# A change to a kernel

A Trainium2 kernel in raw Bass. Each change is traced through the code before it is run; then its result is given, and at the end why.

## The inputs

From the reference program:

~~~python
kernel_name = 'mk_decoder_preln_d2_seqx_r8_7d42bb'
~~~

The reference program's inputs, by name, type and shape:

~~~text
x: float32 [2, 512, 128]
ctx_1024: float32 [2, 77, 128]
L0_attn_Wq: float32 [128, 128]
L0_attn_bq: float32 [128]
L0_attn_Wk: float32 [128, 128]
L0_attn_bk: float32 [128]
L0_attn_Wv: float32 [128, 128]
L0_attn_bv: float32 [128]
L0_attn_Wo: float32 [128, 128]
L0_attn_bo: float32 [128]
L0_attn_sample_idx: int32 [256]
L0_xattn_Wq: float32 [128, 128]
L0_xattn_bq: float32 [128]
L0_xattn_Wk: float32 [128, 128]
L0_xattn_bk: float32 [128]
L0_xattn_Wv: float32 [128, 128]
L0_xattn_bv: float32 [128]
L0_xattn_Wo: float32 [128, 128]
L0_xattn_bo: float32 [128]
L0_ffn_router_weight: float32 [16, 128]
L0_ffn_e_bias: float32 [16]
L0_ffn_gate_w: float32 [16, 64, 128]
L0_ffn_up_w: float32 [16, 64, 128]
L0_ffn_down_w: float32 [16, 128, 64]
L0_ffn_sh_gate_w: float32 [128, 128]
L0_ffn_sh_up_w: float32 [128, 128]
L0_ffn_sh_down_w: float32 [128, 128]
L1_attn_w_r: float32 [128, 128]
L1_attn_w_k: float32 [128, 128]
L1_attn_w_v: float32 [128, 128]
L1_attn_w_g: float32 [128, 128]
L1_attn_w_o: float32 [128, 128]
L1_attn_time_maa_k: float32 [128]
L1_attn_time_maa_v: float32 [128]
L1_attn_time_maa_r: float32 [128]
L1_attn_time_maa_g: float32 [128]
L1_attn_time_decay: float32 [16]
L1_attn_time_faaaa: float32 [16]
L1_attn_ln_g: float32 [128]
L1_attn_ln_b: float32 [128]
L1_xattn_W_q: float32 [128, 128]
L1_xattn_b_q: float32 [128]
L1_xattn_W_k: float32 [128, 128]
L1_xattn_b_k: float32 [128]
L1_xattn_W_v: float32 [128, 128]
L1_xattn_b_v: float32 [128]
L1_xattn_W_o: float32 [128, 128]
L1_xattn_b_o: float32 [128]
L1_ffn_router_w: float32 [4, 128]
L1_ffn_rn_g: float32 [128]
L1_ffn_rn_b: float32 [128]
L1_ffn_w1: float32 [4, 128, 256]
L1_ffn_ln_g: float32 [4, 256]
L1_ffn_ln_b: float32 [4, 256]
L1_ffn_w2: float32 [4, 256, 128]
L1_ffn_on_g: float32 [128]
L1_ffn_on_b: float32 [128]
~~~

## The kernel

This version passes the check below. Parts that the changes do not touch are left out, as marked.

~~~python
from contextlib import ExitStack
import concourse.bass as bass
from concourse import mybir
ALU = mybir.AluOpType
ACT = mybir.ActivationFunctionType
AXX = mybir.AxisListType.X
F32 = mybir.dt.float32
BF16 = mybir.dt.bfloat16
F32R = mybir.dt.float32r
I32 = mybir.dt.int32
U32 = mybir.dt.uint32
P = 128
D = 128
B, S = 2, 512
T = B * S
NT = T // P
CB = S // P
H, HD = 16, 8
NS = 256
TOPK = 31
SLOTS = 32
G = H // 4
NC = 77
NCP = NC + 1
HK = H * NC
NB = -(-HK // P)
VW = D + H
CW = 103
KP = 3 * CW
E, EG = 16, 4
NM = 9
FE, FH = 4, 256
NEG = -3.0e38
STRUCK = 2 * NEG / 3
ASCALE = HD ** -0.5
COLS = ["a_bq", "a_bk", "x0_bq", "x0_bk", "x1_bq", "x1_bk", "maa_k", "maa_v", "maa_r", "maa_g",
        "td", "rn_g", "rn_b", "hn_g", "hn_b"]
COL = {n: i for i, n in enumerate(COLS)}
NCOL = len(COLS) + 16
ROWS = ["a_bv", "a_bo", "x0_bv", "x0_bo", "x1_bv", "x1_bo", "on_g", "on_b"]
ROW = {n: i for i, n in enumerate(ROWS)}
WA = ["a_q", "a_k", "a_v", "a_o"]
WB = ["x0_q", "x0_k", "x0_v", "x0_o", "x1_q", "x1_k", "x1_v", "x1_o"]
WR = ["w_r", "w_k", "w_v", "w_g", "w_o"]
def build(nc, x, sidx, consts, small, selx, bdx, cols, rows, wa, wb, ctxt, wm, rw, wr, tdrow, urow, w1, w2, rwf, ebias, out):
    with ExitStack() as ctx:
        def sb(name, shape, dt=F32):
            return ctx.enter_context(nc.sbuf_tensor(name, shape, dt))
        made = {}
        def s(name):
            if name not in made:
                made[name] = ctx.enter_context(nc.semaphore(name))
            return made[name]
        ps = ctx.enter_context(nc.psum_tensor("ps", [P, 8, 512], F32))
# ... lines 55 to 72 left out
        w1_sb = wm_sb[:, 0:FE * FH]
        w2_sb = wm_sb[:, FE * FH:FE * FH + 8 * P]
        rw_sb = sb("rw_sb", [P, E + FE])
        eb_sb = sb("eb_sb", [P, E])
# ... lines 77 to 81 left out
        def col(n):
            return colsb[:, COL[n]:COL[n] + 1]
        def row(n):
            return rowsb[:, ROW[n] * P:(ROW[n] + 1) * P]
        def w(n):
            for names, t in ((WA, wa_sb), (WB, wb_sb), (WR, wr_sb)):
                if n in names:
                    i = names.index(n)
                    return t[:, i * P:(i + 1) * P]
# ... lines 91 to 93 left out
        KT = sb("KT", [P, B, S])
# ... lines 95 to 98 left out
        QT = big[:, 7168:8192].rearrange("p (b n) -> p b n", b=B)
# ... lines 100 to 104 left out
        def sb2(name, shape):
            with nc.sbuf_tensor(name + "_f", shape, F32) as plain:
                pass
            return plain, sb(name, shape, F32R)
# ... lines 109 to 113 left out
        QH, QL, KH, KL = range(4)
# ... lines 115 to 130 left out
        lamc = sb("lamc", [P, 4])
        def xchunk(c, src):
            return src[:, c // CB, (c % CB) * P:(c % CB + 1) * P]
        def xnchunk(c):
            return xnT[:, c // CB, 1 + (c % CB) * P:1 + (c % CB + 1) * P]
# ... lines 136 to 138 left out
        PRE_ORDER = [(l, kind) for l in range(2) for kind in ("k", 0, 1)]
        KEYS_AT, PRE_AT, QROWS_AT = (1, 9, 17), (2, 6, 10, 14, 18, 22), (26, 29)
# ... lines 141 to 143 left out
        OH = bd[:, :].rearrange("p (c n) -> p c n", c=NT)
        OHT = big[:, 4096:8192].rearrange("p (c n) -> p c n", c=NT)
# ... lines 146 to 156 left out
        MT = attnT[0:32, :, :]
# ... lines 158 to 173 left out
        NPT = 12
        PTx = [aux[:, i * S:(i + 1) * S] for i in range(8)] + [big[:, 4096 + i * S:4096 + (i + 1) * S] for i in range(4)]
        rsx = big[:, 6144:6656]
        NAT_BANK = ((0, 2, 6, 0, 2, 6, 0, 2), (6, 4, 6, 4, 6, 4, 6, 4))
        MAX_BANK = (4, 7)
        MASK_PARTS = ((0, 0, 0, 103, 0), (1, 0, 103, 128, 0), (1, 25, 0, 78, 1), (2, 0, 78, 128, 1), (2, 50, 0, 53, 2))
        V_BANK, SUM_BANK, OUT_BANK = (4, 6), (5, 7), (5, 4)
# ... lines 181 to 193 left out
        GU_BANK = ((0, 2), (1, 3), (6, 7))
        W_BANK = (1, 3, 0, 2)
# ... lines 196 to 202 left out
        GT = aux[:, 2048:3072].rearrange("p (b n) -> p b n", b=B)
# ... lines 204 to 216 left out
        hn = [hn[0][:, c, :] for c in range(CB)] + [hn[1 + c // 2][:, c % 2, :] for c in range(CB)]
        hidT = big[:, 4096:8192].rearrange("p (k n) -> p k n", k=8)
        otm = aux[:, 1024:2048].rearrange("p (c n) -> p c n", c=NT)
        HB = (0, 2, 6)
        fsm = sb("fsm", [P, NT, FE])
        fw = sb("fw", [P, NT, FE])
        f1 = sb("f1", [P, NT])
        f2 = sb("f2", [P, NT])
# ... lines 225 to 232 left out
        def _(sp):
            for b in range(B):
                sp.dma_start(x_tm[:, b * CB:(b + 1) * CB, :], x_v[:, b * CB:(b + 1) * CB, :]).then_inc(s(f"x_in{b}"), 16)
                if b == 0:
                    sp.dma_start(cst[:, :], consts).then_inc(s("in_first"), 16)
                    sp.dma_start(sidx_i, sidx).then_inc(s("in_first"), 16)
                    sp.dma_start(sm[:, :], small).then_inc(s("in_first"), 16)
            sp.dma_start(wa_sb[:, :], wa).then_inc(s("in_attn"), 16)
            sp.dma_start(colsb[:, :], cols).then_inc(s("in_attn"), 16)
            sp.dma_start(rowsb[:, :], rows).then_inc(s("in_attn"), 16)
            sp.dma_start(ctxT[:, :, :], ctxt).then_inc(s("in_ctx"), 16)
            sp.dma_start(wb_sb[:, :], wb).then_inc(s("in_ctx"), 16)
            for c, r0, p0, p1, n in MASK_PARTS:
                sp.dma_start(headsum[r0:r0 + p1 - p0, c, :], bdx[p0:p1, n, 0:32]).then_inc(s("in_ctx"), 16)
            sp.dma_start(tdr[:, :], tdrow).then_inc(s("in_ctx"), 16)
            sp.dma_start(ur[:, :], urow).then_inc(s("in_ctx"), 16)
            sp.dma_start(rw_sb[:, 0:E], rw).then_inc(s("in_moe"), 16)
            sp.dma_start(eb_sb[:, :], ebias).then_inc(s("in_moe"), 16)
            sp.dma_start(wm_sb[:, :], wm).then_inc(s("in_moe"), 16)
            sp.dma_start(wr_sb[:, :], wr).then_inc(s("in_last"), 16)
            sp.dma_start(rw_sb[:, E:E + FE], rwf).then_inc(s("in_last"), 16)
            sp.wait_ge(s("x_up"), NT)
            sp.dma_start(sel_sb, selx).then_inc(s("in_sel"), 16)
            for b in range(B):
                sp.wait_ge(s(f"dn_ps{b}"), NM)
            sp.dma_start(w1_sb, w1).then_inc(s("in_late"), 16)
            sp.dma_start(w2_sb, w2).then_inc(s("in_late"), 16)
            for b in range(B):
                sp.wait_ge(s("final"), b + 1)
                sp.dma_start(out_v[:, b * CB:(b + 1) * CB, :], otm[:, b * CB:(b + 1) * CB, :]).then_inc(s("stored"), 16)
            sp.wait_ge(s("stored"), 16 * B)
        def wait_x(eng, k, c):
            if k == 0:
                eng.wait_ge(s(f"x_in{c // CB}"), 16)
            else:
                eng.wait_ge(s("x_up"), NT * (k - 1) + c + 1)
        @block.tensor
        def _(pe):
            mm, tr = nc.tensor.matmul, nc.tensor.transpose
            def keep_warm(n, bank):
                for _ in range(n):
                    mm(ps[:, bank, :], const16[:, 0:P], const16[:, 0:512], start=True, stop=True)
            def turn_batch(k, b, bank):
                for j in range(CB):
                    pe.wait_ge(s("xn"), NT * k + CB * b + j + 1)
                    i = tr(ps[:, bank, j * P:(j + 1) * P], xn_tm[:, CB * b + j, :], ident)
                i.then_inc(s("xnT_ps"), 1)
            def ln_transpose(k, sem="xn", out_sem="xnT_ps", bank=6):
                for b in range(B):
                    for j in range(CB):
                        pe.wait_ge(s(sem), NT * k + CB * b + j + 1)
                        i = tr(ps[:, bank + b, j * P:(j + 1) * P], xn_tm[:, CB * b + j, :], ident)
                    i.then_inc(s(out_sem), 1)
            pe.wait_ge(s("filled"), 1)
            keep_warm(24, 0)
            pe.wait_ge(s("in_first"), 16 * 3)
            ln_transpose(0)
# ... lines 290 to 308 left out
            def pre_groups():
                for i, (l, kind) in enumerate(PRE_ORDER):
                    if i:
                        pe.wait_ge(s("pre"), i)
                    if kind == "k":
                        r = mm(ps[:, 6, 0:B * NCP], w(f"x{l}_k"), ctxT[:, :, :].rearrange("p b n -> p (b n)"),
                               start=True, stop=True)
                    else:
                        pe.wait_ge(s("ctxrep"), 1)
                        for c in range(3):
# ... lines 319 to 323 left out
            def a_pack(m):
                b, g = m // G, m % G
                mm(ps[:, 6, :], sel4[:, QH, g * P:(g + 1) * P], Qh[:, b, :], start=True, stop=False)
                mm(ps[:, 6, :], sel4[:, QL, g * P:(g + 1) * P], Ql[:, b, :], start=False, stop=True).then_inc(s("a_pk_ps"), 1)
            def q_rows(b):
                for j in range(CB):
                    i = mm(ps[:, 6, j * P:(j + 1) * P], xnchunk(CB * b + j), w("a_q"), start=True, stop=True)
                i.then_inc(s("a_qt_ps"), 1)
            def a_keys(m):
                b, gg = m // 2, m % 2
                if m:
                    pe.wait_ge(s("a_bd"), 2 * m)
                for g in (2 * gg, 2 * gg + 1):
                    o = ps[:, 7, (g % 2) * NS:(g % 2 + 1) * NS]
                    mm(o, sel4[:, KH, g * P:(g + 1) * P], Ksh[:, b, :], start=True, stop=False)
                    i = mm(o, sel4[:, KL, g * P:(g + 1) * P], Ksl[:, b, :], start=False, stop=True)
                i.then_inc(s("a_kp_ps"), 1)
# ... lines 341 to 348 left out
            for n in range(B * G * CB):
# ... lines 350 to 375 left out
                elif n in QROWS_AT:
                    b = QROWS_AT.index(n)
                    if b == 0:
                        pe.wait_ge(s("a_qp"), B * G)
                        pe.wait_ge(s("pre"), 6)
                    else:
                        pe.wait_ge(s("a_qtl"), b)
                    q_rows(b)
# ... lines 384 to 410 left out
            NG = B * G
            for n in range(NG + 3):
                if n < NG:
                    b, g = n // G, n % G
                    pe.wait_ge(s("qbd"), b + 1)
                    pe.wait_ge(s("a_exp"), n - 1) if n >= 2 else pe.wait_ge(s("oh"), B)
                    mm(ps[:, n % 2, :], Qbd[:, b, 4 * g:4 * g + 4, :].rearrange("p h n -> p (h n)"), KT[:, b, :],
                       start=True, stop=True).then_inc(s("ag_ps"), 1)
                m = n - 1
                if 0 <= m < NG:
                    b, g = m // G, m % G
                    pe.wait_ge(s("a_exp"), m + 1)
                    pe.wait_ge(s("pta"), m - 1) if m >= 2 else pe.wait_ge(s("qbd"), B)
                    for c in range(CB):
                        i = tr(ps[:, 2 + m % 2, c * P:(c + 1) * P], Pa[:, m % 2, c * P:(c + 1) * P], ident)
                    i.then_inc(s("pta_ps"), 1)
                m = n - 2
                if 0 <= m < NG:
                    b, g = m // G, m % G
                    pe.wait_ge(s("pta"), m + 1)
                    pe.wait_ge(s("dg"), m - 1) if m >= 2 else pe.wait_ge(s("qbd"), B)
                    for c in range(CB):
                        i = mm(ps[:, 4 + m % 2, 0:32], PTa[:, m % 2, c * P:(c + 1) * P],
# ... lines 434 to 448 left out
            def context(l, k):
                L = f"x{l}"
                keep_warm(8, 2)
                ln_transpose(k)
                keep_warm(3, 2)
                for b in range(B):
                    pe.wait_ge(s("xnT"), 2 * k + b + 1)
# ... lines 456 to 459 left out
                def natural(b, r):
# ... lines 461 to 469 left out
                    elif r == 1:
                        pe.wait_ge(s("x_mneg"), 2 * l + 1)
                    else:
                        pe.wait_ge(s("x_mx"), done + r - 1)
                    for v in range(2):
# ... lines 475 to 477 left out
                def max_transpose(b, j):
                    pe.wait_ge(s("x_mx"), 16 * l + (2 * j + 2 if b == 0 else 16))
                    i = tr(ps[:, MAX_BANK[b], j * P:(j + 1) * P], mxp[:, b, j, :], ident)
                    if j == CB - 1:
                        i.then_inc(s("x_mt_ps"), 1)
                def scores(b, c, g):
                    n, rows, cols = 12 * b + 4 * c + g, slice(32 * g, 32 * g + 32), slice(c * CW, (c + 1) * CW)
                    if n < 4:
                        pe.wait_ge(s("x_mx"), 16 * l + 8)
                    else:
                        pe.wait_ge(s("x_exp"), 24 * l + n - 3)
                    if c == 0 and g == 0:
                        pe.wait_ge(s("x_mneg"), 2 * l + b + 1)
                    mm(ps[0:CW, g, :], Kbd[rows, l, b, cols], QTx[rows, b, :], start=True, stop=False)
                    mm(ps[0:CW, g, :], indT[rows, cols], mneg[rows, b, :], start=False, stop=True).then_inc(s("x_st_ps"), 1)
# ... lines 493 to 507 left out
                def output_half(b, h):
                    pe.wait_ge(s("x_at"), 4 * l + 2 * b + (2 if b == 0 else h + 1))
                    for j in (2 * h, 2 * h + 1):
                        i = mm(ps[:, OUT_BANK[b], j * P:(j + 1) * P], attnT[:, b, j * P:(j + 1) * P], w(f"{L}_o"),
                               start=True, stop=True)
                    i.then_inc(s("x_op_ps"), 1)
# ... lines 514 to 543 left out
            def moe_pair(n):
                return n % 2 if n < 5 else (2, 1, 0)[(n - 5) % 3]
            def gate_up(n):
                b, i = n // NM, n % NM
                g, u = GU_BANK[moe_pair(n)]
                pe.wait_ge(s("xnT"), 2 * 2 + b + 1 if n < 5 else 2 * 2 + 2)
                if n >= 6:
                    pe.wait_ge(s("m_h1"), n - 2)
                elif n in (2, 3, 4):
                    pe.wait_ge(s("m_h1"), n - 1)
                mm(ps[:, g, :], wm_sb[:, i * P:(i + 1) * P], xnT[:, b, 1:S + 1], start=True,
                   stop=True).then_inc(s("g_ps"), 1)
                mm(ps[:, u, :], wm_sb[:, (NM + i) * P:(NM + i + 1) * P], xnT[:, b, 1:S + 1], start=True,
                   stop=True).then_inc(s("u_ps"), 1)
            def expand(m):
                q, v, b = m % 4, m // 4 % 2, m // 8
                pe.wait_ge(s("combT"), b + 1)
                if m < 4:
                    pe.wait_ge(s("m_h1"), 16 + m // 2)
                else:
                    pe.wait_ge(s("m_h2"), m - 3)
                rows = slice(32 * q, 32 * q + E)
                mm(ps[:, W_BANK[q], :], pairsel[rows, v * P:(v + 1) * P], combT[rows, b, :], start=True,
                   stop=True).then_inc(s("w_ps"), 1)
            def down(b, i):
                n = NM * b + i
                if i < NM - 1:
                    pe.wait_ge(s("m_h2"), b * (NM - 1) + i + 1)
                else:
                    pe.wait_ge(s("m_h1"), NM * B)
                for c in range(CB):
                    r = mm(ps[:, 6 + b, c * P:(c + 1) * P], hs[n][:, c * P:(c + 1) * P],
                           wm_sb[:, (2 * NM + i) * P:(2 * NM + i + 1) * P], start=(i == NM - 1 and c == 0),
                           stop=(i == NM - 2), skip_group_check=True)
                r.then_inc(s(f"dn_ps{b}"), 1)
            keep_warm(6, 2)
            output_half(1, 0)
            turn_batch(2, 0, 3)
# ... lines 582 to 621 left out
            for i in range(3, 8):
                down(1, i)
            keep_warm(8, 4)
            pe.wait_ge(s("x_up"), 3 * NT)
            ln_transpose(3)
            keep_warm(3, 4)
            pe.wait_ge(s("in_last"), 16 * 2)
            def r_project_r(b):
                pe.wait_ge(s("mix"), 4 * b + 2)
                if b:
                    pe.wait_ge(s("rbd"), 2)
                    pe.wait_ge(s("r_kv"), 1)
                mm(ps[:, 4, :], w("w_r"), mixes[:, 2, b, :], start=True, stop=True).then_inc(s("r_pj_ps"), 1)
            def r_project_k(b):
                pe.wait_ge(s("mix"), 4 * b + 3)
                if b:
                    pe.wait_ge(s("r_kv"), 2)
                mm(ps[:, (5, 7)[b], :], w("w_k"), mixes[:, 0, b, :], start=True, stop=True).then_inc(s("r_pj_ps"), 1)
            def r_project_rows(b):
                if b:
                    pe.wait_ge(s("rbd"), 4)
                    pe.wait_ge(s("r_kv"), 3)
                else:
                    pe.wait_ge(s("xnT"), 8)
                for j in range(CB):
# ... lines 647 to 654 left out
            def r_project_g(b):
                pe.wait_ge(s("mix_g"), b + 1)
                if b:
                    pe.wait_ge(s("r_g"), 1)
                else:
                    pe.wait_ge(s("r_kv"), 4)
                mm(ps[:, 4, :], w("w_g"), mixes[:, 3, b, :], start=True, stop=True).then_inc(s("r_gp_ps"), 1)
            def r_scores(c):
                b, ts = c // CB, slice((c % CB) * P, (c % CB + 1) * P)
                pe.wait_ge(s("rbd"), 2 * b + (c % CB) // 2 + 1)
                pe.wait_ge(s("r_kt"), b + 1)
                for q in range(4):
                    rows = slice(32 * q, 32 * q + 32)
                    if c >= 1:
                        pe.wait_ge(s("r_p"), 4 * (c - 1) + q + 1)
                    mm(ps[:, q, :], KTr[rows, b, ts], Rbd[rows, b, :, ts], start=True, stop=True).then_inc(s("r_s_ps"), 1)
            def r_state(c):
                if c % CB < CB - 1:
                    pe.wait_ge(s("r_kv"), 2 * (c // CB) + 2)
                    pe.wait_ge(s("r_vt"), c // CB + 1)
                    if c >= 1:
                        pe.wait_ge(s("um"), c - c // CB)
                    mm(ps[:, 5, 0:P], Ktm[:, c, :], V_tm[:, c, :], start=True, stop=True).then_inc(s("u_st_ps"), 1)
# ... lines 678 to 692 left out
            def r_mean(b):
                pe.wait_ge(s("r_y"), b + 1)
                mm(ps[:, 6 + b, :], bdiag, yc[:, b, :], start=True, stop=True).then_inc(s("r_mean_ps"), 1)
            def r_variance(b):
                pe.wait_ge(s("r_sq"), b + 1)
                for j in range(CB):
                    i = mm(ps[:, 6 + b, j * H:(j + 1) * H], sq[:, b, j * P:(j + 1) * P], hmask, start=True, stop=True)
                i.then_inc(s("r_var_ps"), 1)
            def r_spread(b):
                pe.wait_ge(s("r_rs"), b + 1)
                for j in range(CB):
                    i = mm(ps[:, 6 + b, j * P:(j + 1) * P], gx[b][:, j * P:(j + 1) * P],
                           ident, start=True, stop=True)
                i.then_inc(s("r_sp_ps"), 1)
            def r_output(b):
                pe.wait_ge(s("r_yg"), b + 1)
                pe.wait_ge(s("r_g"), B)
                pe.wait_ge(s("um"), B * (CB - 1))
                for c in range(CB * b, CB * b + CB):
                    i = mm(ps[:, 4 + b, (c % CB) * P:(c % CB + 1) * P], xchunk(c, yc), w("w_o"), start=True, stop=True)
                i.then_inc(s("r_op_ps"), 1)
            r_project_r(0)
            r_project_k(0)
            r_project_rows(0)
            for c in range(NT + 1):
                if c < NT:
                    r_scores(c)
                if c == 0:
                    r_project_r(1)
                    r_project_k(1)
                if c >= 1:
                    r_out(c - 1)
                if c == 1:
                    r_project_rows(1)
                if c in (2, 3):
                    r_project_g(c - 2)
                if c < NT:
                    r_state(c)
                if c == CB + 1:
                    r_mean(0)
                if c == CB + 2:
                    r_variance(0)
            r_spread(0)
            r_mean(1)
            r_variance(1)
            r_output(0)
            r_spread(1)
            r_output(1)
            output_half = context(1, 4)
            def f_hidden(c):
                pe.wait_ge(s("xnT"), 2 * 5 + c // CB + 1)
                if c >= 3:
                    pe.wait_ge(s("f_hn"), 3 * (c - 2))
                    pe.wait_ge(s("f_hv"), c - 2)
                for v in range(2):
                    i = mm(ps[:, HB[c % 3] + v, :], xnchunk(c), w1_sb[:, v * 512:(v + 1) * 512], start=True, stop=True)
                i.then_inc(s("f_h_ps"), 1)
            def f_turn(b, qs):
                pe.wait_ge(s("f_hn"), 3 * CB * (b + 1))
                pe.wait_ge(s("f_hv"), CB * (b + 1))
                for q in qs:
                    r = 8 * b + q
                    if r == 0:
                        pe.wait_ge(s("fsub"), 1)
                    if r >= 2:
                        pe.wait_ge(s("f_hT"), r - 1)
                    for j in range(CB):
                        i = tr(ps[:, 4 + r % 2, j * P:(j + 1) * P], hn[CB * b + j][:, q * P:(q + 1) * P], ident)
                    i.then_inc(s("f_hT_ps"), 1)
            def f_down(b):
                pe.wait_ge(s("f_hT"), 8 * (b + 1))
                for j in range(CB):
                    c = CB * b + j
                    if c == 0:
                        pe.wait_ge(s("f_hn"), 3 * 6)
                        pe.wait_ge(s("f_hv"), 6)
                    if c >= 2:
                        pe.wait_ge(s("f_cmb"), c - 1)
                    for e in range(FE):
                        for v in range(2):
                            i = mm(ps[:, 6 + c % 2, e * P:(e + 1) * P], hidT[:, 2 * e + v, j * P:(j + 1) * P],
                                   w2_sb[:, (2 * e + v) * P:(2 * e + v + 1) * P], start=(v == 0), stop=(v == 1))
                    i.then_inc(s("f_o_ps"), 1)
            keep_warm(6, 2)
            output_half(1, 0)
            turn_batch(5, 0, 3)
            pe.wait_ge(s("in_late"), 16 * 2)
            f_hidden(0)
            output_half(1, 1)
            f_hidden(1)
            f_hidden(2)
            turn_batch(5, 1, 5)
            f_hidden(3)
            pe.wait_ge(s("rwgb"), 2)
            pe.wait_ge(s("xnT"), 2 * 5 + 2)
            for c in range(NT):
                mm(ps[:, 4, c * FE:(c + 1) * FE], xnchunk(c), rwgb[:, 0:FE], start=True, stop=True)
            mm(ps[:, 4, NT * FE:(NT + 1) * FE], ones, rwgb[:, FE:2 * FE], start=True, stop=True).then_inc(s("fl_ps"), 1)
            f_hidden(4)
            f_turn(0, range(2))
            f_hidden(5)
            f_turn(0, range(2, 4))
            f_hidden(6)
            f_turn(0, range(4, 6))
            f_hidden(7)
            f_turn(0, range(6, 8))
            f_down(0)
            f_turn(1, range(8))
            f_down(1)
        @block.scalar
        def _(act):
            A = nc.scalar.activation
            def copy_batch(k, b, bank):
                act.wait_ge(s("xnT_ps"), 2 * k + b + 1)
                A(xnT[:, b, 1:S + 1], ps[:, bank, :], ACT.Copy).then_inc(s("xnT"), 1)
            def ln_copy(k):
                for b in range(B):
                    if k == 0 and b == 0:
                        act.wait_ge(s("filled"), 2)
                    act.wait_ge(s("xnT_ps"), 2 * k + b + 1)
                    A(xnT[:, b, 1:S + 1], ps[:, 6 + b, :], ACT.Copy).then_inc(s("xnT"), 1)
            ln_copy(0)
            for b in range(B):
                act.wait_ge(s("xsamp_ps"), b + 1)
                A(xsamp[:, b, :], ps[:, b, 0:NS], ACT.Copy).then_inc(s("xsamp"), 1)
            act.wait_ge(s("in_attn"), 16 * 3)
            for b in range(B):
                act.wait_ge(s("ks_ps"), b + 1)
                A(KsT[:, b, :], ps[:, 2 + b, 0:NS], ACT.Identity, bias=col("a_bk")).then_inc(s("ks"), 1)
            for b in range(B):
                act.wait_ge(s("ks"), b + 1)
                A(Ksh[:, b, :], KsT[:, b, :], ACT.Copy).then_inc(s("ksh"), 1)
            for b in range(B):
                act.wait_ge(s("a_q_ps"), b + 1)
                A(QT[:, b, :], ps[:, 4 + b, :], ACT.Identity, bias=col("a_bq")).then_inc(s("a_q"), 1)
                act.wait_ge(s("a_q"), b + 1)
                A(Qh[:, b, :], QT[:, b, :], ACT.Copy).then_inc(s("a_qh"), 1)
            act.wait_ge(s("in_first"), 16 * 3)
            def key_blocks(m):
                act.wait_ge(s("a_kp_ps"), m + 1)
                for v in range(2):
                    u = 2 * m + v
                    if u >= 4:
                        act.wait_ge(s("as_ps"), CB * (u - 3))
                    for j in range(4):
                        i = A(bda[:, u % 4, j, :], ps[:, 7, v * NS:(v + 1) * NS], ACT.Copy, scale=quad[:, j:j + 1])
                    i.then_inc(s("a_bd"), 1)
            def query_rows(m):
                act.wait_ge(s("a_pk_ps"), m + 1)
                A(Qp[:, m % G, (m // G) * S:(m // G + 1) * S], ps[:, 6, :], ACT.Copy).then_inc(s("a_qp"), 1)
            key_blocks(0)
            query_rows(0)
            for b in range(B):
                act.wait_ge(s("a_k_ps"), b + 1)
                A(KT[:, b, :], ps[:, b, :], ACT.Identity, bias=col("a_bk")).then_inc(s("a_k"), 1)
            def pre_copies():
                for i, (l, kind) in enumerate(PRE_ORDER):
                    act.wait_ge(s("pre_ps"), i + 1)
                    if kind == "k":
                        act.wait_ge(s("bkm"), 2)
                        src = ps[:, 6, 0:B * NCP].rearrange("p (b n) -> p b n", b=B)[:, :, 0:NC]
                        for j in range(4):
                            r = A(Kbd[:, l, :, j * NC:(j + 1) * NC], src, ACT.Identity, scale=gm[:, j:j + 1], bias=bkm[:, l, j:j + 1])
                    else:
                        r = A(Vst[0:CW, l, kind, :, :], ps[0:CW, 6, 0:3 * P].rearrange("p (c n) -> p c n", c=3), ACT.Copy)
                    r.then_inc(s("pre"), 1)
                    yield
            pre = pre_copies()
            for n in range(B * G * CB):
                m = n // CB
                if n % 4 == 0 and m + 1 < B * G:
                    query_rows(m + 1)
                elif n in KEYS_AT:
                    key_blocks(1 + KEYS_AT.index(n))
                elif n in PRE_AT:
                    next(pre)
                elif n in QROWS_AT:
                    b = QROWS_AT.index(n)
                    act.wait_ge(s("a_qt_ps"), b + 1)
# ... lines 872 to 905 left out
            def context(l, k):
                L = f"x{l}"
# ... lines 908 to 911 left out
                def negative_max(b):
                    act.wait_ge(s("x_mt_ps"), 2 * l + b + 1)
                    A(mneg[:, b, :], ps[:, MAX_BANK[b], :], ACT.Copy, scale=-1.0).then_inc(s("x_mneg"), 1)
# ... lines 915 to 930 left out
            def silu(n):
                act.wait_ge(s("g_ps"), n + 1)
                g = GU_BANK[n % 2 if n < 5 else (2, 1, 0)[(n - 5) % 3]][0]
                A(hs[n], ps[:, g, :], ACT.Silu).then_inc(s("m_silu"), 1)
            copy_batch(2, 0, 3)
# ... lines 936 to 949 left out
            def r_blocks(b, h):
                ts = slice(h * 256, (h + 1) * 256)
                act.wait_ge(s("r_pj_ps"), 4 * b + 1)
                for j in range(4):
                    i = A(Rbd[:, b, j, ts], ps[:, 4, ts], ACT.Copy, scale=gm[:, j:j + 1])
                i.then_inc(s("rbd"), 1)
            def r_keys(b):
                act.wait_ge(s("r_pj_ps"), 4 * b + 2)
                A(KTr[:, b, :], ps[:, (5, 7)[b], :], ACT.Copy).then_inc(s("r_kt"), 1)
            def r_values(b):
                act.wait_ge(s("r_pj_ps"), 4 * b + 4)
                A(V_tm[:, CB * b:CB * b + CB, :], ps[:, (6, 7)[b], :].rearrange("p (c d) -> p c d", c=CB),
                  ACT.Copy).then_inc(s("r_vt"), 1)
            def r_gates(b):
                act.wait_ge(s("r_gp_ps"), b + 1)
                A(GT[:, b, :], ps[:, 4, :], ACT.Silu).then_inc(s("r_g"), 1)
            def r_sum(b):
                act.wait_ge(s("y_ps"), 4 * CB * (b + 1))
                A(yc[:, b, :], ps[:, 6 + b, :], ACT.Copy).then_inc(s("r_y"), 1)
            def r_deviation(b):
                act.wait_ge(s("r_var"), b + 1)
                A(gn[:, b, :], gv[:, b, :], ACT.Sqrt).then_inc(s("r_sd"), 1)
# ... lines 972 to 992 left out
            def f_norm(c):
                act.wait_ge(s("f_st"), c + 1)
                for e in range(FE - 1):
                    if e == 2:
                        act.wait_ge(s("f_hv"), c + 1)
                    A(hn[c][:, e * FH:(e + 1) * FH], ps[:, HB[c % 3] + e // 2, (e % 2) * FH:(e % 2 + 1) * FH],
                      ACT.Identity, scale=frs[:, c, e:e + 1], bias=fnm[:, c, e:e + 1]).then_inc(s("f_hn"), 1)
            def f_relu(b, q):
                act.wait_ge(s("f_hT_ps"), 8 * b + q + 1)
                if b == 1 and q == 0:
                    act.wait_ge(s("f_o_ps"), CB)
                A(hidT[:, q, :], ps[:, 4 + (8 * b + q) % 2, :], ACT.Relu, scale=colsb[:, len(COLS) + q:len(COLS) + q + 1],
                  bias=colsb[:, len(COLS) + 8 + q:len(COLS) + 9 + q]).then_inc(s("f_hT"), 1)
            f_norm(0)
            f_norm(1)
# ... lines 1008 to 1018 left out
        def _(dve):
            V = nc.vector
            chain = [0]
            def link(ins):
                chain[0] += 1
                ins.then_inc(s("dve_chain"), 1)
                dve.wait_ge(s("dve_chain"), chain[0])
            def ln_stats(k, b):
                cs = range(CB * b, CB * b + CB)
                for c in cs:
                    wait_x(dve, k, c)
                    i = V.bn_stats(st[:, c, :], x_tm[:, c, :])
                link(i)
                for c in cs:
                    i = V.bn_aggr(mv[:, c, :], st[:, c, :])
                link(i)
                V.tensor_scalar(veps[:, CB * b:CB * b + CB], mv[:, CB * b:CB * b + CB, 1], 1e-5, None,
                                ALU.add).then_inc(s("veps"), 1)
            def ln_norm(k, b):
                dve.wait_ge(s("rstd"), 2 * k + b + 1)
                for c in range(CB * b, CB * b + CB):
                    V.tensor_scalar(xn_tm[:, c, :], x_tm[:, c, :], mv[:, c, 0:1], rstd[:, c:c + 1],
                                    ALU.subtract, ALU.mult).then_inc(s("xn"), 1)
            def add_residual(bank, b, sem, ops):
                dve.wait_ge(s(ops), b + 1)
                cs = slice(CB * b, CB * b + CB)
                V.tensor_tensor(x_tm[:, cs, :], ps[:, bank, :].rearrange("p (c d) -> p c d", c=CB), x_tm[:, cs, :],
                                ALU.add).then_inc(s(sem), CB)
# ... lines 1047 to 1092 left out
            for r in range(4):
# ... lines 1094 to 1097 left out
                if r == 3:
                    link(i)
                else:
                    link(V.match_replace(nxt, v, cur, NEG))
            link(V.tensor_copy(idxf[:, :], idx[:, :]))
# ... lines 1103 to 1115 left out
            def place(n):
                V.tensor_scalar(OHT[:, n, :], iota_row, idxcol[:, n:n + 1], None, ALU.is_equal).then_inc(s("oht"), 1)
# ... lines 1118 to 1147 left out
            def context(l, xbk, after):
                def take_max(b, r):
                    j, u = r // 2, r % 2
                    bank = NAT_BANK[b][r]
                    dve.wait_ge(s("x_s_ps"), 2 * (16 * l + 8 * b + r + 1))
                    V.tensor_reduce(mxp[:, b, j, 64 * u:64 * u + 64:HD].rearrange("p (v h) -> p v h", v=2),
                                    ps[:, bank:bank + 2, 0:4 * NC].rearrange("p v (h n) -> p v h n", n=NC),
                                    AXX, ALU.max).then_inc(s("x_mx"), 1)
                def normalise(b, halves):
                    dve.wait_ge(s("x_sum"), 24 * l + 12 * b + 12)
                    for h in halves:
                        half_of = slice(h * 256, h * 256 + 256)
                        src, r = ps[:, SUM_BANK[b], half_of], rsx[:, half_of]
                        if l == 0:
                            link(V.tensor_scalar(r, src, 1e-9, None, ALU.add))
                            src = r
                        link(V.reciprocal(r, src))
                        if h == 0:
                            dve.wait_ge(s("x_pv"), 24 * l + 12 * b + 12)
                        V.tensor_tensor(attnT[:, b, half_of], ps[:, V_BANK[b], half_of], r, ALU.mult).then_inc(s("x_at"), 1)
                def add_output(b):
                    dve.wait_ge(s("x_op_ps"), 4 * l + 2 * b + 2)
                    dve.wait_ge(s("xb"), xbk + b + 1)
                    cs = slice(CB * b, CB * b + CB)
                    V.tensor_tensor(x_tm[:, cs, :], ps[:, OUT_BANK[b], :].rearrange("p (c d) -> p c d", c=CB), x_tm[:, cs, :],
                                    ALU.add).then_inc(s("x_up"), CB)
# ... lines 1174 to 1184 left out
            def product(n):
                u = GU_BANK[n % 2 if n < 5 else (2, 1, 0)[(n - 5) % 3]][1]
                dve.wait_ge(s("m_silu"), n + 1)
                dve.wait_ge(s("u_ps"), n + 1)
                V.tensor_tensor(hs[n], hs[n], ps[:, u, :], ALU.mult).then_inc(s("m_h1"), 1)
# ... lines 1190 to 1205 left out
            def r4(i):
                return rt[:, :, 4 * i:4 * i + 4]
# ... lines 1208 to 1218 left out
            def rank_of(vals, cnt, dst, before, t1, t2):
                me = vals.unsqueeze(3).broadcast_to([P, NT, cnt, cnt])
                other = vals.unsqueeze(2).broadcast_to([P, NT, cnt, cnt])
                bm = before.unsqueeze(1).broadcast_to([P, NT, cnt, cnt])
                V.tensor_tensor(t1, other, me, ALU.is_gt)
                link(V.tensor_tensor(t2, other, me, ALU.is_equal))
                link(V.tensor_tensor(t2, t2, bm, ALU.mult))
                link(V.tensor_tensor(t1, t1, t2, ALU.add))
                link(V.reduce_sum(dst, t1, AXX))
# ... lines 1228 to 1257 left out
            def add_bonus(h):
                V.scalar_tensor_tensor(out=Wtab[:, h, :], in0=ident, scalar=ur[:, h:h + 1], in1=Wtab[:, h, :],
                                       op0=ALU.mult, op1=ALU.add)
# ... lines 1261 to 1281 left out
            def r_decay_queries(b):
                dve.wait_ge(s("rbd"), 2 * b + 2)
                V.tensor_tensor(Rw[:, b, :].rearrange("p (c t) -> p c t", c=CB), ps[:, 4, :].rearrange("p (c t) -> p c t", c=CB),
                                rpow[:, :].unsqueeze(1).broadcast_to([P, CB, P]), ALU.mult).then_inc(s("r_kv"), 1)
            def r_decay_keys(b):
                dve.wait_ge(s("r_pj_ps"), 4 * b + 3)
                V.tensor_tensor(Ktm[:, CB * b:CB * b + CB, :], ps[:, (7, 4)[b], :].rearrange("p (c d) -> p c d", c=CB),
                                kpow[:, :].unsqueeze(1).broadcast_to([P, CB, D]), ALU.mult).then_inc(s("r_kv"), 1)
# ... lines 1290 to 1292 left out
            def r_centre(b):
                dve.wait_ge(s("r_mean_ps"), b + 1)
                V.scalar_tensor_tensor(out=yc[:, b, :], in0=ps[:, 6 + b, :], scalar=-1.0 / HD, in1=yc[:, b, :],
                                       op0=ALU.mult, op1=ALU.add).then_inc(s("r_yc"), 1)
                dve.wait_ge(s("r_yc"), b + 1)
                V.tensor_tensor(sq[:, b, :], yc[:, b, :], yc[:, b, :], ALU.mult).then_inc(s("r_sq"), 1)
            def r_variance(b):
                dve.wait_ge(s("r_var_ps"), b + 1)
                V.tensor_scalar(gv[:, b, :], ps[:, 6 + b, 0:CB * H], 1.0 / HD, 64e-5, ALU.mult, ALU.add).then_inc(s("r_var"), 1)
            def r_scale(b):
                r, t = gy[:, b, :], gn[:, b, :]
                dve.wait_ge(s("r_sd"), b + 1)
                link(V.reciprocal(r, t))
                link(V.tensor_tensor(t, r, gv[:, b, :], ALU.mult))
                link(V.scalar_tensor_tensor(out=t, in0=t, scalar=-0.5, in1=r, op0=ALU.mult, op1=ALU.mult))
                wide = [P, CB * H, HD]
                V.scalar_tensor_tensor(out=gx[b].rearrange("p (g d) -> p g d", d=HD), in0=t.unsqueeze(2).broadcast_to(wide),
                                       scalar=1.5, in1=r.unsqueeze(2).broadcast_to(wide), op0=ALU.add,
                                       op1=ALU.mult).then_inc(s("r_rs"), 1)
            def r_gate(b):
                y = yc[:, b, :]
                dve.wait_ge(s("r_sp_ps"), b + 1)
                link(V.tensor_tensor(y, y, ps[:, 6 + b, :], ALU.mult))
                link(V.tensor_scalar(y, y, col("hn_g"), col("hn_b"), ALU.mult, ALU.add))
                V.tensor_tensor(y, y, GT[:, b, :], ALU.mult).then_inc(s("r_yg"), 1)
            for m in range(NT):
# ... lines 1319 to 1325 left out
                if j < CB - 1:
# ... lines 1327 to 1334 left out
                    if j == 0:
                        V.tensor_copy(St[:, k % 2, :], Um[:, :]).then_inc(s("state"), 1)
                    else:
                        dve.wait_ge(s("state"), k)
                        V.scalar_tensor_tensor(out=St[:, k % 2, :], in0=St[:, (k - 1) % 2, :], scalar=w128, in1=Um[:, :],
# ... lines 1340 to 1353 left out
            def add_recurrence(b):
                dve.wait_ge(s("r_op_ps"), b + 1)
                cs = slice(CB * b, CB * b + CB)
                V.tensor_tensor(x_tm[:, cs, :], ps[:, 4 + b, :].rearrange("p (c d) -> p c d", c=CB), x_tm[:, cs, :],
                                ALU.add).then_inc(s("x_up"), CB)
# ... lines 1359 to 1368 left out
            def f_stats(c):
                dve.wait_ge(s("f_h_ps"), c + 1)
                for e in range(FE):
                    i = V.bn_stats(fst[:, e, :], ps[:, HB[c % 3] + e // 2, (e % 2) * FH:(e % 2 + 1) * FH])
                link(i)
                for e in range(FE):
                    i = V.bn_aggr(fmv[:, c, e, :], fst[:, e, :])
                link(i)
                V.tensor_scalar(fve[:, c, :], fmv[:, c, :, 1], 1e-5, None, ALU.add).then_inc(s("f_ve"), 1)
            def f_shift(c):
                dve.wait_ge(s("f_rs"), c + 1)
                V.scalar_tensor_tensor(out=fnm[:, c, :], in0=fmv[:, c, :, 0], scalar=-1.0, in1=frs[:, c, :],
                                       op0=ALU.mult, op1=ALU.mult).then_inc(s("f_st"), 1)
                e = FE - 1
                V.tensor_scalar(hn[c][:, e * FH:(e + 1) * FH], ps[:, HB[c % 3] + 1, FH:2 * FH], fmv[:, c, e, 0:1],
                                frs[:, c, e:e + 1], ALU.subtract, ALU.mult).then_inc(s("f_hv"), 1)
            def f_combine(c):
                dve.wait_ge(s("f_o_ps"), c + 1)
                bank = ps[:, 6 + c % 2, :]
                link(V.tensor_scalar(otm[:, c, :], bank[:, 0:P], fw[:, c, 0:1], None, ALU.mult))
                for e in range(1, FE):
                    i = V.scalar_tensor_tensor(out=otm[:, c, :], in0=bank[:, e * P:(e + 1) * P], scalar=fw[:, c, e:e + 1],
                                               in1=otm[:, c, :], op0=ALU.mult, op1=ALU.add)
                    if e < FE - 1:
                        link(i)
                i.then_inc(s("f_cmb"), 1)
            f_stats(0)
            ln_norm(5, 1)
            f_stats(1)
            f_shift(0)
            link(V.tensor_tensor(f2[:, :], rstd[:, :], rstd[:, :], ALU.mult))
            link(V.tensor_tensor(f2[:, :], f2[:, :], mv[:, :, 1], ALU.mult))
            V.tensor_scalar(f2[:, :], f2[:, :], 1e-5, None, ALU.add).then_inc(s("f_v2"), 1)
            f_stats(2)
            f_shift(1)
            f_shift(2)
            dve.wait_ge(s("fl_ps"), 1)
            dve.wait_ge(s("f_r2"), 1)
            raw = ps[:, 4, 0:NT * FE].rearrange("p (c e) -> p c e", e=FE)
            link(V.tensor_tensor(lg[:, :, :], raw, f2[:, :].unsqueeze(2).broadcast_to([P, NT, FE]), ALU.mult))
            link(V.tensor_tensor(lg[:, :, :], lg[:, :, :], ps[:, 4, NT * FE:(NT + 1) * FE].unsqueeze(1).broadcast_to([P, NT, FE]),
                                 ALU.add))
            link(V.tensor_reduce(f1[:, :], lg[:, :, :], AXX, ALU.max))
            V.tensor_tensor(fsm[:, :, :], lg[:, :, :], f1[:, :].unsqueeze(2).broadcast_to([P, NT, FE]),
                            ALU.subtract).then_inc(s("fsub"), 1)
            f_stats(3)
            f_shift(3)
            f_stats(4)
            dve.wait_ge(s("fexp"), 1)
            link(V.reduce_sum(f1[:, :], fsm[:, :, :], AXX))
            link(V.reciprocal(f1[:, :], f1[:, :]))
            link(V.tensor_tensor(fsm[:, :, :], fsm[:, :, :], f1[:, :].unsqueeze(2).broadcast_to([P, NT, FE]), ALU.mult))
            f_shift(4)
            rank_of(fsm[:, :, :], FE, fw[:, :, :], before4, c1, c2)
            f_stats(5)
            link(V.tensor_scalar(fw[:, :, :], fw[:, :, :], 1.5, None, ALU.is_lt))
            link(V.tensor_tensor(fw[:, :, :], fw[:, :, :], fsm[:, :, :], ALU.mult))
            link(V.reduce_sum(f1[:, :], fw[:, :, :], AXX))
            link(V.tensor_scalar(f1[:, :], f1[:, :], 1e-8, None, ALU.add))
            f_shift(5)
            link(V.reciprocal(f1[:, :], f1[:, :]))
            link(V.tensor_tensor(fw[:, :, :], fw[:, :, :], f1[:, :].unsqueeze(2).broadcast_to([P, NT, FE]), ALU.mult))
            f_stats(6)
            f_shift(6)
            f_stats(7)
            f_shift(7)
            def last_layernorm(b):
                cs = range(CB * b, CB * b + CB)
                sl = slice(CB * b, CB * b + CB)
                dve.wait_ge(s("f_cmb"), CB * (b + 1))
                for c in cs:
                    i = V.bn_stats(st[:, c, :], otm[:, c, :])
                link(i)
                for c in cs:
                    i = V.bn_aggr(mv[:, c, :], st[:, c, :])
                link(i)
                V.tensor_scalar(veps[:, sl], mv[:, sl, 1], 1e-5, None, ALU.add).then_inc(s("veps"), 1)
                dve.wait_ge(s("rstd"), 2 * 6 + b + 1)
                for c in cs:
                    i = V.tensor_scalar(otm[:, c, :], otm[:, c, :], mv[:, c, 0:1], rstd[:, c:c + 1], ALU.subtract, ALU.mult)
                link(i)
                link(V.tensor_tensor(otm[:, sl, :], otm[:, sl, :], row("on_g").unsqueeze(1).broadcast_to([P, CB, D]), ALU.mult))
                dve.wait_ge(s("xb"), 6 + b + 1)
                V.tensor_tensor(otm[:, sl, :], otm[:, sl, :], x_tm[:, sl, :], ALU.add).then_inc(s("final"), 1)
            for b in range(B):
                for j in range(CB):
                    f_combine(CB * b + j)
                last_layernorm(b)
        @block.gpsimd
        def _(pool):
            Gp = nc.gpsimd
            def inv_std(k):
                for b in range(B):
                    pool.wait_ge(s("veps"), 2 * k + b + 1)
                    sl = slice(CB * b, CB * b + CB)
                    Gp.tensor_tensor(rstd[:, sl], veps[:, sl], half[:, 0:CB], ALU.pow).then_inc(s("rstd"), 1)
            def with_bias(k, name):
                for b in range(B):
                    pool.wait_ge(s("xn"), NT * k + CB * (b + 1))
                    sl = slice(CB * b, CB * b + CB)
                    Gp.tensor_tensor(x_tm[:, sl, :], x_tm[:, sl, :], row(name).unsqueeze(1).broadcast_to([P, CB, D]),
                                     ALU.add).then_inc(s("xb"), 1)
            def repeat_context():
                for b in range(B):
                    Gp.tensor_copy(ctx4[:, b, 0:4 * NC].rearrange("p (h n) -> p h n", h=4),
                                   ctxT[:, b, 0:NC].unsqueeze(1).broadcast_to([P, 4, NC]))
                Gp.memset(ctx4[:, :, 4 * NC:KP], 0.0).then_inc(s("ctxrep"), 1)
            def prepare_blocks():
                Gp.memset(mxp[:, :, :, :], 0.0)
                Gp.memset(indT[:, 4 * NC:KP].bitcast(F32), 0.0)
                Gp.memset(Kbd[:, :, :, 4 * NC:KP], 0.0).then_inc(s("x_init"), 1)
            def value_blocks(l):
                for b in range(B):
                    pool.wait_ge(s("pre"), 3 * l + 2 + b)
                    v = Vst[0:CW, l, b, :, :]
                    Gp.tensor_tensor(v, v, row(f"x{l}_bv")[0:CW].unsqueeze(1).broadcast_to([CW, 3, P]), ALU.add).then_inc(s("vb"), 1)
                    pool.wait_ge(s("vb"), 2 * l + b + 1)
                    v = v.rearrange("p c (g n) -> p c g n", g=G)
                    Gp.tensor_tensor(v, v, headsum[0:CW, :, :].unsqueeze(2).broadcast_to([CW, 3, G, 32]), ALU.mult).then_inc(s("vbdx"), 1)
            Gp.memset(half[:, :], -0.5).then_inc(s("filled"), 1)
            Gp.memset(xnT[:, :, 0:1], 0.0).then_inc(s("filled"), 1)
            Gp.memset(sel4[:, :, :].bitcast(F32), 0.0).then_inc(s("filled"), 1)
            pool.wait_ge(s("filled"), 1)
            inv_std(0)
            pool.wait_ge(s("in_first"), 16 * 3)
            pool.wait_ge(s("filled"), 3)
            for t, where in terms.items():
                i = Gp.tensor_copy(sel4[:, t, :].rearrange("p (h t d) -> p h t d", t=4, d=HD)[:, :, where, :],
                                   ident.rearrange("p (h d) -> p h d", d=HD).unsqueeze(2).broadcast_to([P, H, 2, HD]))
            i = Gp.tensor_copy(ones_r[:, :], ones[0:32, :])
            i.then_inc(s("sel"), 1)
            pool.wait_ge(s("in_ctx"), 16 * 9)
            repeat_context()
            prepare_blocks()
            pool.wait_ge(s("in_attn"), 16 * 3)
            pool.wait_ge(s("lam"), 2)
            Gp.tensor_scalar(lamr[:, :], lamr[:, :], 3.0e38, None, ALU.min).then_inc(s("lam_ok"), 1)
            Gp.tensor_scalar(lamc[:, 0:1], lamc[:, 0:1], 3.0e38, None, ALU.min).then_inc(s("lam_ok"), 1)
            pool.wait_ge(s("lam_ok"), 2)
            Gp.tensor_scalar(lamc[:, 1:2], lamc[:, 0:1], -1.0, None, ALU.mult).then_inc(s("lam_ok"), 2)
            Gp.tensor_tensor(Wtab[:, :, :], gapT.unsqueeze(1).broadcast_to([P, H, P]),
                             lamr[:, ::HD].unsqueeze(2).broadcast_to([P, H, P]), ALU.mult).then_inc(s("gap"), 1)
            with_bias(0, "a_bo")
            value_blocks(0)
            value_blocks(1)
            Gp.memset(Vx[:, :, :, :], 0.0).then_inc(s("filled"), 1)
            pool.wait_ge(s("wexp"), 1)
            Gp.tensor_tensor(Wtab[:, :, :], Wtab[:, :, :], causal.unsqueeze(1).broadcast_to([P, H, P]),
                             ALU.mult).then_inc(s("wmask"), 1)
            inv_std(1)
            pool.wait_ge(s("x_mx"), 2)
            with_bias(1, "x0_bo")
            Gp.memset(comb[:, :, :, E:32], 0.0).then_inc(s("filled"), 1)
            inv_std(2)
            inv_std(3)
            pool.wait_ge(s("filled"), 5)
            def mix_gate(b):
                pool.wait_ge(s("mix"), 4 * (b + 1))
                pool.wait_ge(s("r_kv"), 2)
                Gp.tensor_tensor(mixes[:, 3, b, :], xx[:, b, :], col("maa_g").broadcast_to([P, S]), ALU.mult).then_inc(s("mix_gx"), 1)
                pool.wait_ge(s("mix_gx"), b + 1)
                Gp.tensor_tensor(mixes[:, 3, b, :], mixes[:, 3, b, :], xnT[:, b, 1:S + 1], ALU.add).then_inc(s("mix_g"), 1)
# ... lines 1531 to 1551 left out
def kernel(**inputs):
# ... lines 1553 to 1559 left out
    def every(v):
        return np.broadcast_to(v, (P,) + v.shape)
    def side(parts):
        return np.concatenate(parts, axis=1)
# ... lines 1564 to 1609 left out
    for n, v in given.items():
        arrays[f"{n}_dram"] = np.ascontiguousarray(v)
        args.append(nc.dram_tensor(f"{n}_dram", v.shape, mybir.dt.from_np(v.dtype), kind="ExternalInput").ap())
    args.append(nc.dram_tensor("out_dram", (B, S, D), F32, kind="ExternalOutput").ap())
# ... lines 1614 to 1616 left out
~~~

## The check

Each version is built for the chip and then run in the instruction-level simulator with its race detector on. The run must end, and the outputs must be finite and agree with the reference within bounds. A version can fail by a data race, a semaphore race, a deadlock, NaN or inf, wrong values, a read of memory that it has not written, or a refusal by the build. The simulator fills memory that was never written with NaN and refuses most reads of bytes that still belong to an earlier tile.

## Change 1, to the kernel above

~~~diff
--- before.py
+++ after.py
@@ -773,6 +773,13 @@
                             i = mm(ps[:, 6 + c % 2, e * P:(e + 1) * P], hidT[:, 2 * e + v, j * P:(j + 1) * P],
                                    w2_sb[:, (2 * e + v) * P:(2 * e + v + 1) * P], start=(v == 0), stop=(v == 1))
                     i.then_inc(s("f_o_ps"), 1)
+            def f_expert(e):
+                pe.wait_ge(s("f_hT"), 8 + 2 * e + 2)
+                for j in range(CB):
+                    for v in range(2):
+                        i = mm(ps[:, j, e * P:(e + 1) * P], hidT[:, 2 * e + v, j * P:(j + 1) * P],
+                               w2_sb[:, (2 * e + v) * P:(2 * e + v + 1) * P], start=(v == 0), stop=(v == 1))
+                i.then_inc(s("f_oe_ps"), 1)
             keep_warm(6, 2)
             output_half(1, 0)
             turn_batch(5, 0, 3)
@@ -782,12 +789,14 @@
             f_hidden(1)
             f_hidden(2)
             turn_batch(5, 1, 5)
-            f_hidden(3)
             pe.wait_ge(s("rwgb"), 2)
             pe.wait_ge(s("xnT"), 2 * 5 + 2)
             for c in range(NT):
                 mm(ps[:, 4, c * FE:(c + 1) * FE], xnchunk(c), rwgb[:, 0:FE], start=True, stop=True)
             mm(ps[:, 4, NT * FE:(NT + 1) * FE], ones, rwgb[:, FE:2 * FE], start=True, stop=True).then_inc(s("fl_ps"), 1)
+            keep_warm(4, 5)
+            f_hidden(3)
+            keep_warm(6, 5)
             f_hidden(4)
             f_turn(0, range(2))
             f_hidden(5)
@@ -797,8 +806,13 @@
             f_hidden(7)
             f_turn(0, range(6, 8))
             f_down(0)
-            f_turn(1, range(8))
-            f_down(1)
+            f_turn(1, range(4))
+            f_expert(0)
+            f_turn(1, range(4, 6))
+            f_expert(1)
+            f_turn(1, range(6, 8))
+            f_expert(2)
+            f_expert(3)
         @block.scalar
         def _(act):
             A = nc.scalar.activation
@@ -1450,10 +1464,25 @@
                 link(V.tensor_tensor(otm[:, sl, :], otm[:, sl, :], row("on_g").unsqueeze(1).broadcast_to([P, CB, D]), ALU.mult))
                 dve.wait_ge(s("xb"), 6 + b + 1)
                 V.tensor_tensor(otm[:, sl, :], otm[:, sl, :], x_tm[:, sl, :], ALU.add).then_inc(s("final"), 1)
-            for b in range(B):
+            def combine_expert(e):
+                dve.wait_ge(s("f_oe_ps"), e + 1)
                 for j in range(CB):
-                    f_combine(CB * b + j)
-                last_layernorm(b)
+                    c, src = CB + j, ps[:, j, e * P:(e + 1) * P]
+                    if e == 0:
+                        i = V.tensor_scalar(otm[:, c, :], src, fw[:, c, 0:1], None, ALU.mult)
+                    else:
+                        i = V.scalar_tensor_tensor(out=otm[:, c, :], in0=src, scalar=fw[:, c, e:e + 1], in1=otm[:, c, :],
+                                                   op0=ALU.mult, op1=ALU.add)
+                if e < FE - 1:
+                    link(i)
+                else:
+                    i.then_inc(s("f_cmb"), CB)
+            for j in range(CB):
+                f_combine(j)
+            last_layernorm(0)
+            for e in range(FE):
+                combine_expert(e)
+            last_layernorm(1)
         @block.gpsimd
         def _(pool):
             Gp = nc.gpsimd
~~~

### Trace

1. The diff, hunk by hunk.
 - PE gains `f_expert(e)`. It waits `f_hT` >= 8+2e+2, writes `ps[:, j, e*P:(e+1)*P]` for j = 0..3 (banks 0 to 3), reads `hidT[:, 2e+v]` and `w2_sb`, and increments the new semaphore `f_oe_ps`.
 - `f_hidden(3)` moves behind the router matmuls (bank 4, `fl_ps`). `keep_warm(4, 5)` and `keep_warm(6, 5)` write bank 5 on either side of it.
 - `f_turn(1, range(8))` and `f_down(1)` become four slices of turns interleaved with `f_expert(0..3)`.
 - DVE gains `combine_expert(e)`. It waits `f_oe_ps` >= e+1, reads banks 0..3 columns e*128..e*128+127, writes `otm[:, 4..7]`, and uses `link`, or `f_cmb` += 4 at the end. The final loop becomes combine 0..3, layernorm 0, four experts, layernorm 1.

2. Could `keep_warm` overwrite live data in bank 5? `turn_batch(5, 1, 5)` writes bank 5. Before the router matmuls PE waits `xnT` >= 12, and `copy_batch` increments `xnT` on completion of its read of the bank. Both warm runs come after that wait. The next user of bank 5 is `f_turn(0)` at r = 1, also on PE, and matmuls complete in program order. `const16` is the operand already used by `keep_warm(6, 2)` just before. This closes.

3. Does moving `f_hidden(3)` create a cycle? DVE runs `f_stats(2)`, `f_shift(1)`, `f_shift(2)`, then `dve.wait_ge(s("fl_ps"), 1)`. It reaches `f_stats(3)`, the first DVE wait on `f_h_ps` >= 4, only afterwards. `f_norm(3)` waits `f_st` >= 4, which comes from `f_shift(3)`, later still. The ACT order around it is left out. However, the old program already needed the `xnT` and `fexp` work to fit around `fl_ps`: any ACT copy placed behind `f_norm(3)` would have blocked `fl_ps` there as well. `f_hidden(3)` itself waits `f_hn` >= 3 and `f_hv` >= 1, met by chunk 0. No cycle shows.

4. Is `hidT` ready for each expert? For e = 0 the wait is `f_hT` >= 10, so relus 8 and 9 (batch 1, q = 0, 1) are done. For e = 1 it is 12, for e = 3 it is 16. The expert reads q = 2e and 2e+1, so the counts match. Overwriting batch 0's `hidT` is guarded by `act.wait_ge(s("f_o_ps"), CB)` at b = 1, q = 0, and `f_down(0)` raises `f_o_ps` to 4 before `f_turn(1)`. The turns for q = 0..3 are issued before `f_expert(0)`, so relus 8 and 9 can run. This closes.

5. Are banks 0 to 3 free at `f_expert(0)`? `f_hidden(6)` used banks 0 and 1, and `f_hidden(7)` used banks 2 and 3. `f_turn(1, ...)` waits `f_hn` >= 24 and `f_hv` >= 8. These cover `f_norm(7)` on ACT and `f_shift(7)` on DVE, with each `f_stats` linked earlier on DVE. All readers are finished before the first expert write. The entry is clean.

6. Does the accumulation survive? Each 128-column group is start at v = 0 and stop at v = 1, back to back in one bank. A later start clears the bits of the bank, not the data, so expert 0's columns 0..127 stay intact while expert 1 writes 128..255. Values are correct if accesses do not collide.

7. Semaphore counts. `f_combine(0..3)` takes `f_cmb` to 4 and the last combine adds 4, reaching 8, which is what `last_layernorm(1)` waits for. Within each expert the four DVE instructions write distinct chunks, and the wait sits on the last one of a strict FIFO queue. The link of each of experts 0 to 2 precedes the next read of the same `otm` chunk. `f_oe_ps` has one producer, reaching 1, 2, 3, 4. This closes.

8. Could the earlier `otm[:, 4..7]` write hit `hn[4..7]`, still read by turns q = 4..7? `otm` is `aux[:, 1024:2048]`. The definition of the `hn` pieces is left out, so the overlap cannot be decided from the printed lines.

9. The remaining question is what keeps PE out of banks 0 to 3 while DVE reads them.
 - The removed `f_down(1)` had two such guards: it signalled `f_o_ps` only after the whole bank was written, and for c >= 2 it waited `f_cmb` >= c-1 before re-entering bank 6+c%2. `f_expert` has neither.
 - First trip: PE finishes expert 0 and sets `f_oe_ps` = 1. DVE may then read bank 0 columns 0..127, bank 1, bank 2 and bank 3. PE goes on through turns 4 and 5 and waits only `f_hT` >= 12, an ACT count. It then writes bank 0 columns 128..255.
 - ACT's relus depend on `f_hT_ps` and `f_o_ps` and on no `combine_expert` by DVE. Nothing orders `combine_expert(0)` against `f_expert(1)`.
 - Middle trip: `f_expert(2)` waits `f_hT` >= 14 while DVE may be in `combine_expert(0)` or `(1)`.
 - Last trip: `f_expert(3)` follows `f_expert(2)` at once with `f_hT` >= 16, while `f_oe_ps` = 3 already lets DVE read the same four banks.

10. Do disjoint columns save it? The Trainium skill's PSUM page states that TensorE writing and VectorE reading one bank and quadrant at once raises a collision even at disjoint columns, and that PSUM must be guarded by bank and quadrant, not by address. All 128 partitions are touched by both, so every quadrant is shared. The surrounding code obeys that rule: `f_norm` waits `f_hv` before touching the bank whose other half DVE reads, and `output_half` waits both halves when its bank is the sum bank. Here the guard is missing.

11. Could timing hide it? DVE reaches `combine_expert(0)` only after four combines and `last_layernorm(0)`, so PE may already be deep in its experts, and the actual overlap may be short or absent on one schedule. No semaphore makes it so. A detector working on ordering would still object. One that judges only overlapping bytes would not.

12. Forecast. Counts, data readiness and accumulation hold. The outstanding fault is the unordered PE write and DVE read in banks 0 to 3, a PSUM bank conflict. The unseen `hn` layout is a lesser doubt of the same class.

Verdict before the run: it fails with a data race (chance of passing: 27 in 100).

### Result

The version failed with a data race.

~~~text
PsumBankConflict: PSUM bank conflict (core 0): DVE READ(ps) and the earlier PE WRITE(ps) both use PSUM bank 0, partitions 0-31, and nothing orders them: the earlier instruction is PE instruction #1176 and engine DVE is only synchronized with PE instructions through #1166.
Prior Instruction I-1907 :  PE Matmult out=[dt.float32@ps_set+128:[[4096, 128], [1, 128]]] in=[dt.float32@wm_sb_set+1408:[[3456, 128], [1, 128]], dt.float32@big_set+5632:[[8192, 128], [1, 128]]] start_tensor_calc=False stop_tensor_calc=True tile_size=(128, 128) tile_position=(0, 0) 
Current Instruction I-3667 : DVE TensorScalarPtr wait:S[f_oe_ps]>=1 out=[dt.float32@aux_set+1536:[[4096, 128], [1, 128]]] in=[dt.float32@ps_set:[[4096, 128], [1, 128]], dt.float32@fw_set+16:[[32, 128], [1, 1]]] op0=AluOpType.mult reverse0=False op1=AluOpType.bypass reverse1=False apply_transpose=False is_tensor_scalar_addr=False is_scalar_tensor_tensor=False is_tensor_tensor_scan=False negate_second_output=False 
~~~

## Trying a fix

Step 9 found this: DVE I-3667, released by `f_oe_ps` >= 1, reads bank 0 columns 0..127, while PE #1176, columns 128..255 from `f_expert(1)`, lies beyond #1166. One bank per expert, chunks side by side, separates them without a wait.

~~~diff
--- before.py
+++ after.py
@@ -778,5 +778,5 @@
                 for j in range(CB):
                     for v in range(2):
-                        i = mm(ps[:, j, e * P:(e + 1) * P], hidT[:, 2 * e + v, j * P:(j + 1) * P],
+                        i = mm(ps[:, e, j * P:(j + 1) * P], hidT[:, 2 * e + v, j * P:(j + 1) * P],
                                w2_sb[:, (2 * e + v) * P:(2 * e + v + 1) * P], start=(v == 0), stop=(v == 1))
                 i.then_inc(s("f_oe_ps"), 1)
@@ -1468,5 +1468,5 @@
                 dve.wait_ge(s("f_oe_ps"), e + 1)
                 for j in range(CB):
-                    c, src = CB + j, ps[:, j, e * P:(e + 1) * P]
+                    c, src = CB + j, ps[:, e, j * P:(j + 1) * P]
                     if e == 0:
                         i = V.tensor_scalar(otm[:, c, :], src, fw[:, c, 0:1], None, ALU.mult)
~~~

Each of banks 0 to 3 is written by one expert only, and DVE enters bank e after `f_oe_ps` >= e+1, when PE never returns to it. Both sides use the same columns, and the four groups in a bank close one after another. Counts stay unchanged. The left-out `hn` layout remains a small risk for `otm[:, 4..7]`; the already unordered writes of `otm[:, 0..3]` make an overlap unlikely. Chance of passing: 92 in 100.

The patched version passed the check.

The pass confirms that a bank per expert orders both sides by `f_oe_ps` alone, and that no other fault that the check finds remained behind the reported conflict; the patched version was not run on a chip. The patch cures the fault, adds no wait and gives up no overlap or part of the change. The forecast's remark on `hn` guessed at left-out lines, and said so. The two edits only work together, and neither was tested alone.

## Why change 1 failed

The rule, applied by the message and stated by the Trainium skill's PSUM page, is ordering by bank and quadrant, not by address. Before the change `f_down(1)` filled a whole bank before it raised `f_o_ps`, and its wait for `f_cmb` >= c-1 kept it out of a bank until DVE had combined the chunk there. On a chip, accesses that overlap in time would raise `PSUM_COLLISION` and mostly give wrong reads; whether they overlap is not run.

The trace in hindsight. The forecast was right. Step 9 decided it, and step 10 supplied the bank and quadrant rule. Two details of the trace are wrong, and the verdict rests on neither. Step 1 counts four slices of turns, but the diff has three: `range(4)`, `range(4, 6)` and `range(6, 8)`. Step 9 says that PE waits only `f_hT`; `f_turn` also repeats its waits on `f_hn` and `f_hv`, already met by then.

Step 3 leaned on left-out ACT lines, and step 2 assumed that the unprinted copy of batch 1 is `copy_batch`. Step 8 left the overlap of `otm` with `hn` open. The patched version keeps the moved `f_hidden(3)`, both warm runs and the early `otm` writes, so for the simulator those doubts are settled. Step 11's doubt over the detector is settled too: it objects to disjoint columns in one bank.

To carry over. When a producer is split into slices that another engine consumes while later slices are still being written, check which PSUM banks and quadrants each slice shares with the slice being read. Disjoint columns do not help: put the slices in different banks or quadrants, make the producer wait for the reader, or let the reader wait until the last slice in the bank is written.
